# Rework of the DLRM interaction layout: duplicate vector slots and in-engine placement of the leftover pairs instead of DMA packing

A Trainium2 kernel in raw Bass, reviewed for correctness before it was run.

## The reference

~~~python
import numpy as np
import jax
import jax.numpy as jnp
def _softmax(x, axis=-1):
    return jax.nn.softmax(x, axis=axis)
def _gelu(x):
    return jax.nn.gelu(x, approximate=True)
def _silu(x):
    return jax.nn.silu(x)
def _sigmoid(x):
    return jax.nn.sigmoid(x)
def _layernorm(x, axis=-1, eps=1e-05):
    m = jnp.mean(x, axis=axis, keepdims=True)
    v = jnp.var(x, axis=axis, keepdims=True)
    return (x - m) / jnp.sqrt(v + eps)
def _scatter_add(tgt, idx, src, axis=0):
    return tgt.at[idx].add(src)
def _segment_sum(src, seg, n):
    return jax.ops.segment_sum(src, seg, n)
kernel_name = 'mk_dlrm_tower_d1_rec_r8_61515e'
def setup_inputs(seed: int=0):
    np.random.seed(seed)
    _w = jnp.asarray
    def _rec_inputs():
        import jax
        import jax.numpy as jnp
        _tk = jax.random.key(seed)
        ids = jnp.stack([jax.random.randint(jax.random.fold_in(_tk, 200 + f), (512,), 0, v, jnp.int32) for f, v in enumerate([1000, 1250, 125000, 12500, 1250, 1250, 1250, 1250, 1250, 1000, 1250, 12500, 1000, 1250, 12500, 12500, 1000, 1000, 12500, 1000, 12500, 12500, 1000, 12500, 1250, 1000])], axis=1)
        tbl_0 = 0.05 * jax.random.normal(jax.random.fold_in(_tk, 500 + 0), (1000, 128), jnp.float32)
        tbl_1 = 0.05 * jax.random.normal(jax.random.fold_in(_tk, 500 + 1), (1250, 128), jnp.float32)
        tbl_2 = 0.05 * jax.random.normal(jax.random.fold_in(_tk, 500 + 2), (125000, 128), jnp.float32)
        tbl_3 = 0.05 * jax.random.normal(jax.random.fold_in(_tk, 500 + 3), (12500, 128), jnp.float32)
        tbl_4 = 0.05 * jax.random.normal(jax.random.fold_in(_tk, 500 + 4), (1250, 128), jnp.float32)
        tbl_5 = 0.05 * jax.random.normal(jax.random.fold_in(_tk, 500 + 5), (1250, 128), jnp.float32)
        tbl_6 = 0.05 * jax.random.normal(jax.random.fold_in(_tk, 500 + 6), (1250, 128), jnp.float32)
        tbl_7 = 0.05 * jax.random.normal(jax.random.fold_in(_tk, 500 + 7), (1250, 128), jnp.float32)
        tbl_8 = 0.05 * jax.random.normal(jax.random.fold_in(_tk, 500 + 8), (1250, 128), jnp.float32)
        tbl_9 = 0.05 * jax.random.normal(jax.random.fold_in(_tk, 500 + 9), (1000, 128), jnp.float32)
        tbl_10 = 0.05 * jax.random.normal(jax.random.fold_in(_tk, 500 + 10), (1250, 128), jnp.float32)
        tbl_11 = 0.05 * jax.random.normal(jax.random.fold_in(_tk, 500 + 11), (12500, 128), jnp.float32)
        tbl_12 = 0.05 * jax.random.normal(jax.random.fold_in(_tk, 500 + 12), (1000, 128), jnp.float32)
        tbl_13 = 0.05 * jax.random.normal(jax.random.fold_in(_tk, 500 + 13), (1250, 128), jnp.float32)
        tbl_14 = 0.05 * jax.random.normal(jax.random.fold_in(_tk, 500 + 14), (12500, 128), jnp.float32)
        tbl_15 = 0.05 * jax.random.normal(jax.random.fold_in(_tk, 500 + 15), (12500, 128), jnp.float32)
        tbl_16 = 0.05 * jax.random.normal(jax.random.fold_in(_tk, 500 + 16), (1000, 128), jnp.float32)
        tbl_17 = 0.05 * jax.random.normal(jax.random.fold_in(_tk, 500 + 17), (1000, 128), jnp.float32)
        tbl_18 = 0.05 * jax.random.normal(jax.random.fold_in(_tk, 500 + 18), (12500, 128), jnp.float32)
        tbl_19 = 0.05 * jax.random.normal(jax.random.fold_in(_tk, 500 + 19), (1000, 128), jnp.float32)
        tbl_20 = 0.05 * jax.random.normal(jax.random.fold_in(_tk, 500 + 20), (12500, 128), jnp.float32)
        tbl_21 = 0.05 * jax.random.normal(jax.random.fold_in(_tk, 500 + 21), (12500, 128), jnp.float32)
        tbl_22 = 0.05 * jax.random.normal(jax.random.fold_in(_tk, 500 + 22), (1000, 128), jnp.float32)
        tbl_23 = 0.05 * jax.random.normal(jax.random.fold_in(_tk, 500 + 23), (12500, 128), jnp.float32)
        tbl_24 = 0.05 * jax.random.normal(jax.random.fold_in(_tk, 500 + 24), (1250, 128), jnp.float32)
        tbl_25 = 0.05 * jax.random.normal(jax.random.fold_in(_tk, 500 + 25), (1000, 128), jnp.float32)
        _rk = jax.random.fold_in(_tk, 7)
        r_dense_proj = -0.000520686 + 1.00062 * jax.random.normal(jax.random.fold_in(_rk, 101), (512, 128), jnp.float32)
        W_top1 = 0.0405887 * jax.random.normal(jax.random.fold_in(_tk, 801), (607, 512), jnp.float32)
        W_top2 = 0.0441942 * jax.random.normal(jax.random.fold_in(_tk, 802), (512, 256), jnp.float32)
        W_top3 = 0.0625 * jax.random.normal(jax.random.fold_in(_tk, 803), (256, 1), jnp.float32)
        b_top1 = jnp.zeros((512,), jnp.float32)
        b_top2 = jnp.zeros((256,), jnp.float32)
        return (r_dense_proj, ids, tbl_0, tbl_1, tbl_2, tbl_3, tbl_4, tbl_5, tbl_6, tbl_7, tbl_8, tbl_9, tbl_10, tbl_11, tbl_12, tbl_13, tbl_14, tbl_15, tbl_16, tbl_17, tbl_18, tbl_19, tbl_20, tbl_21, tbl_22, tbl_23, tbl_24, tbl_25, W_top1, b_top1, W_top2, b_top2, W_top3)
    r_dense_proj, ids, tbl_0, tbl_1, tbl_2, tbl_3, tbl_4, tbl_5, tbl_6, tbl_7, tbl_8, tbl_9, tbl_10, tbl_11, tbl_12, tbl_13, tbl_14, tbl_15, tbl_16, tbl_17, tbl_18, tbl_19, tbl_20, tbl_21, tbl_22, tbl_23, tbl_24, tbl_25, W_top1, b_top1, W_top2, b_top2, W_top3 = _rec_inputs()
    def _L0_rec_setup():
        import jax, jax.numpy as jnp
        import numpy as np
        key = jax.random.key(seed)
        k1, k2 = jax.random.split(key)
        B, N_SPARSE, D = (2048, 26, 128)
        dense_proj = jax.random.normal(k1, (B, D), dtype=jnp.float32)
        sparse_embs = jax.random.normal(k2, (B, N_SPARSE, D), dtype=jnp.float32)
        return {'dense_proj': dense_proj, 'sparse_embs': sparse_embs}
    _L0_rec_all = _L0_rec_setup()
    _L0_rec_in = {k: v for k, v in _L0_rec_all.items() if k in ()}
    del _L0_rec_all
    return {'r_dense_proj': r_dense_proj, 'ids': ids, 'tbl_0': tbl_0, 'tbl_1': tbl_1, 'tbl_2': tbl_2, 'tbl_3': tbl_3, 'tbl_4': tbl_4, 'tbl_5': tbl_5, 'tbl_6': tbl_6, 'tbl_7': tbl_7, 'tbl_8': tbl_8, 'tbl_9': tbl_9, 'tbl_10': tbl_10, 'tbl_11': tbl_11, 'tbl_12': tbl_12, 'tbl_13': tbl_13, 'tbl_14': tbl_14, 'tbl_15': tbl_15, 'tbl_16': tbl_16, 'tbl_17': tbl_17, 'tbl_18': tbl_18, 'tbl_19': tbl_19, 'tbl_20': tbl_20, 'tbl_21': tbl_21, 'tbl_22': tbl_22, 'tbl_23': tbl_23, 'tbl_24': tbl_24, 'tbl_25': tbl_25, 'W_top1': W_top1, 'b_top1': b_top1, 'W_top2': W_top2, 'b_top2': b_top2, 'W_top3': W_top3}
def reference(r_dense_proj, ids, tbl_0, tbl_1, tbl_2, tbl_3, tbl_4, tbl_5, tbl_6, tbl_7, tbl_8, tbl_9, tbl_10, tbl_11, tbl_12, tbl_13, tbl_14, tbl_15, tbl_16, tbl_17, tbl_18, tbl_19, tbl_20, tbl_21, tbl_22, tbl_23, tbl_24, tbl_25, W_top1, b_top1, W_top2, b_top2, W_top3):
    import jax
    import jax.numpy as jnp
    def _L0_rec_ref(dense_proj, sparse_embs):
        import jax, jax.numpy as jnp
        import numpy as np
        all_vecs = jnp.concatenate([dense_proj[:, None, :], sparse_embs], axis=1)
        n = all_vecs.shape[1]
        interactions = jnp.einsum('bnd,bmd->bnm', all_vecs, all_vecs)
        rows, cols = np.triu_indices(n, k=1)
        interact_flat = interactions[:, rows, cols]
        return jnp.concatenate([dense_proj, interact_flat], axis=1)
    e = jnp.stack([tbl_0[ids[:, 0]], tbl_1[ids[:, 1]], tbl_2[ids[:, 2]], tbl_3[ids[:, 3]], tbl_4[ids[:, 4]], tbl_5[ids[:, 5]], tbl_6[ids[:, 6]], tbl_7[ids[:, 7]], tbl_8[ids[:, 8]], tbl_9[ids[:, 9]], tbl_10[ids[:, 10]], tbl_11[ids[:, 11]], tbl_12[ids[:, 12]], tbl_13[ids[:, 13]], tbl_14[ids[:, 14]], tbl_15[ids[:, 15]], tbl_16[ids[:, 16]], tbl_17[ids[:, 17]], tbl_18[ids[:, 18]], tbl_19[ids[:, 19]], tbl_20[ids[:, 20]], tbl_21[ids[:, 21]], tbl_22[ids[:, 22]], tbl_23[ids[:, 23]], tbl_24[ids[:, 24]], tbl_25[ids[:, 25]]], axis=1)
    z = _L0_rec_ref(r_dense_proj, e)
    z = z.reshape(z.shape[0], -1)
    h = jnp.concatenate([z, r_dense_proj], axis=1)
    h = jnp.maximum(h @ W_top1 + b_top1, 0.0)
    h = jnp.maximum(h @ W_top2 + b_top2, 0.0)
    y = h @ W_top3
    return y
_drawn_inputs = setup_inputs
def setup_inputs(seed=0):
    import zlib
    import numpy as np
    out = dict(_drawn_inputs(seed))
    spreads = {'b_top1': (0.0, 0.1), 'b_top2': (0.0, 0.1)}
    factors = {}
    for name, (base, spread) in spreads.items():
        noise = np.random.default_rng([zlib.crc32(name.encode()), seed]).standard_normal(out[name].shape)
        drawn = base * np.exp(spread * noise) if base else spread * noise
        out[name] = jnp.asarray(drawn.astype(out[name].dtype))
    for name, factor in factors.items():
        out[name] = (out[name] * factor).astype(out[name].dtype)
    return out
~~~

## The kernel before

This version passed the check below.

~~~python
import concourse.bass as bass
from concourse import mybir
from contextlib import ExitStack
def dlrm_tower(nc, dense, ids, ids_t, tables, w1, b1, w2, b2, w3, y_out):
    fp32 = mybir.dt.float32
    bf16 = mybir.dt.bfloat16
    int32 = mybir.dt.int32
    ALU = mybir.AluOpType
    ACT = mybir.ActivationFunctionType
    P = 128
    B, D = dense.shape
    F = len(tables)
    NV = F + 1
    H1, H2 = w2.shape
    TILES = B // P
    OC1, OC2 = H1 // P, H2 // P
    PAIRS = NV * (NV - 1) // 2
    HOT = [17, 20, 23, 26]
    HOT_STEP = HOT[1] - HOT[0]
    ROWS = tables[HOT[0] - 1].shape[0]
    PC = 8
    RP = ROWS // PC
    assert all(tables[v - 1].shape[0] == ROWS for v in HOT) and RP * PC == ROWS and RP <= P and ROWS < 2 ** 15
    ORDER = [v for v in range(F, -1, -1) if v not in HOT]
    UNITS = [ORDER[i:i + 4] for i in range(0, len(ORDER), 4)]
    NU = len(UNITS)
    HEAD_UNITS = 4
    PAIR_UNITS = 2
    HEAD_AFTER = [[0], [1, 2], [3]] + [[] for _ in HOT[3:]]
    assert NU % PAIR_UNITS == 0
    def pair_columns(i):
        vs = [v for k in range(PAIR_UNITS * i, PAIR_UNITS * (i + 1)) for v in UNITS[k] if v > 0]
        return slice(min(vs) - 1, max(vs))
    SLOTS = 32
    QUAD = P // SLOTS
    CH = -(-NV // QUAD)
    PACKED = (CH + 1) // 2
    SPAN = 128
    RQ = 1024 // SPAN
    FILLS = P // QUAD // RQ
    FILLED = FILLS // 2
    DVE_SAMPLES, ACT_SAMPLES = (0, 1), (2, 3)
    def moved(c):
        return CH - c, QUAD * c + 1, NV - QUAD * c - 1
    for c in range(PACKED, CH):
        into, row, rows = moved(c)
        assert 0 < into < PACKED and rows <= QUAD * into + 1
    def pair_row(n, m):
        return D + n * NV - n * (n + 1) // 2 + m - n - 1
    ids_v = ids.rearrange("(t p) f -> t p f", p=P)
    dense_v = dense.rearrange("(t p) d -> t p d", p=P)
    ctx = ExitStack()
    with ctx:
        def sb(name, shape, dt=fp32):
            return ctx.enter_context(nc.sbuf_tensor(name, shape, dt))
        def pb(name, shape):
            return ctx.enter_context(nc.psum_tensor(name, shape, fp32))
        def sem(name):
            return ctx.enter_context(nc.semaphore(name))
        ident = sb("ident", [P, P])
        idx = sb("idx", [P, F], int32)
        vecs = sb("vecs", [P, NV, D])
        xT = sb("xT", [P, P, SLOTS])
        denseT = sb("denseT", [P, P])
        gram = sb("gram", [P, CH, P])
        w1p = sb("w1p", [P, PACKED, H1])
        w1d = sb("w1d", [P, 2, H1])
        w2s = sb("w2s", [P, OC1, H2])
        w3s = sb("w3s", [P, OC2])
        b1s = sb("b1s", [P, OC1])
        b2s = sb("b2s", [P, OC2])
        h1 = sb("h1", [P, OC1, P])
        h2 = sb("h2", [P, OC2, P])
        y_row = sb("y_row", [1, B])
        hot_ids = sb("hot_ids", [P, len(HOT), B], int32)
        hot_ids16 = sb("hot_ids16", [P, len(HOT), B], mybir.dt.int16)
        hot_table = sb("hot_table", [RP, len(HOT), PC, D])
        row_int = sb("row_int", [P, PC], int32)
        row_no = sb("row_no", [P, PC])
        hot_part = sb("hot_part", [RP, len(HOT), 3, PC, D], bf16)
        hot_left = sb("hot_left", [RP, 2, PC, D])
        one_hot = sb("one_hot", [RP, len(HOT), PC, B], bf16)
        zero = sb("zero", [P, 1])
        hotT = sb("hotT", [P, B, len(HOT)])
        ps_t = [pb(f"ps_t{i}", [P, 4, P]) for i in range(2)]
        ps_g = [pb(f"ps_g{i}", [P, RQ, SPAN]) for i in range(2)]
        ps_m = [pb(f"ps_m{i}", [P, 4, P]) for i in range(2)]
        ps_h1 = [ps_m[o // 2][:, o % 2, :] for o in range(OC1)]
        ps_h2 = [ps_g[o][:, 0, :] for o in range(OC2)]
        ps_y = ps_m[0][0:1, 2, :]
        ps_hot = [ps_g[j // 2][:, j % 2 * 4:j % 2 * 4 + 4, :].rearrange("p a b -> p (a b)") for j in range(len(HOT))]
        w1p_zeroed = sem("w1p_zeroed")
        xT_zeroed = sem("xT_zeroed")
        ident_zero = sem("ident_zero")
        ident_ready = sem("ident_ready")
        rows_counted = sem("rows_counted")
        row_no_ready = sem("row_no_ready")
        hot_ids16_ready = sem("hot_ids16_ready")
        idx_in = [sem(f"idx_in{i}") for i in range(NU // PAIR_UNITS)]
        dense_in = sem("dense_in")
        gathers_begun = sem("gathers_begun")
        gathered = [sem(f"gathered{k}") for k in range(NU)]
        hot_ids_in = [sem(f"hot_ids_in{j}") for j in range(len(HOT))]
        hot_table_in = [sem(f"hot_table_in{j}") for j in range(len(HOT))]
        part_hi = sem("part_hi")
        part_left = sem("part_left")
        part_mid = sem("part_mid")
        part_lo = sem("part_lo")
        zero_ready = sem("zero_ready")
        one_hot_ready = sem("one_hot_ready")
        hot_sums = sem("hot_sums")
        hot_moved = sem("hot_moved")
        hot_placed = sem("hot_placed")
        w1d_in = sem("w1d_in")
        w1d_added = sem("w1d_added")
        denseT_ready = sem("denseT_ready")
        w1p_in = sem("w1p_in")
        w2_in = sem("w2_in")
        bias_in = sem("bias_in")
        transposed = sem("transposed")
        xT_dve = sem("xT_dve")
        xT_act = sem("xT_act")
        dots = [sem(f"dots{r}") for r in range(2)]
        gram_dve = [sem(f"gram_dve{r}") for r in range(2)]
        gram_act = [sem(f"gram_act{r}") for r in range(2)]
        packed = sem("packed")
        h1_sums = [sem(f"h1_sums{i}") for i in range(2)]
        h1_dve = sem("h1_dve")
        h1_act = sem("h1_act")
        h2_sums = [sem(f"h2_sums{o}") for o in range(2)]
        h2_dve = sem("h2_dve")
        h2_act = sem("h2_act")
        y_sums = sem("y_sums")
        y_copied = sem("y_copied")
        y_stored = sem("y_stored")
        def evacuate_unit(copy, k):
            vs = UNITS[k]
            a = 0
            while a < len(vs):
                e = a + 1
                while e < len(vs) and vs[e] == vs[e - 1] - 1:
                    e += 1
                lo = len(vs) - e
                src = ps_t[k % 2][:, lo:lo + e - a, :].rearrange("p v b -> p b v")
                last = copy(xT[:, :, vs[e - 1]:vs[a] + 1], src)
                a = e
            return last
        def evacuate_gram(copy, i, samples):
            for s in samples:
                own = ps_g[i % 2][SLOTS * s:SLOTS * (s + 1), :, 0:QUAD * QUAD * CH]
                own = own.rearrange("p q (s c g) -> p s g c q", s=QUAD, g=QUAD)[:, s]
                for g in range(QUAD):
                    dst = gram[SLOTS * g:SLOTS * (g + 1), :, i * RQ * QUAD:(i + 1) * RQ * QUAD]
                    dst = dst.rearrange("p c (q s) -> p s c q", s=QUAD)[:, s]
                    last = copy(dst, own[:, g])
            return last
        def wait(eng, signal, value):
            if not isinstance(value, int) or value > 0:
                eng.wait_ge(signal, value)
        block = ctx.enter_context(nc.Block())
        @block.sync
        def _(sp):
            def load_idx(t, i):
                cols = pair_columns(i)
                sp.dma_start(idx[:, cols], ids_v[t][:, cols]).then_inc(idx_in[i], 16)
            def load_dense(t):
                sp.dma_start(vecs[:, 0, :], dense_v[t]).then_inc(dense_in, 16)
            load_idx(0, 0)
            for j, v in enumerate(HOT):
                sp.dma_start(hot_ids[:, j, :], ids_t[v - 1:v, :].to_broadcast([P, B])).then_inc(hot_ids_in[j], 16)
                sp.dma_start(hot_table[:, j, :, :], tables[v - 1].rearrange("(p c) d -> p c d", c=PC)
                             ).then_inc(hot_table_in[j], 16)
                if j == 0:
                    for i in range(1, NU // PAIR_UNITS):
                        load_idx(0, i)
            load_dense(0)
            sp.dma_start(w1d[:, 0, :], w1[0:D, :]).then_inc(w1d_in, 16)
            sp.dma_start(w1d[:, 1, :], w1[D + PAIRS:D + PAIRS + D, :]).then_inc(w1d_in, 16)
            with nc.allow_non_contiguous_dma(reason="biases and the last layer, once, under 2 KB each"):
                sp.dma_start(b1s[:, :], b1.rearrange("(c p) -> p c", p=P)).then_inc(bias_in, 16)
                sp.dma_start(b2s[:, :], b2.rearrange("(c p) -> p c", p=P)).then_inc(bias_in, 16)
                sp.dma_start(w2s[:, :, :], w2.rearrange("(c p) n -> p c n", p=P)).then_inc(w2_in, 16)
                sp.dma_start(w3s[:, :], w3.rearrange("(c p) o -> p (c o)", p=P)).then_inc(w2_in, 16)
            sp.wait_ge(w1p_zeroed, 1)
            for n in range(F):
                c, p0 = n // QUAD, n + 1
                if c >= PACKED:
                    into, row, _ = moved(c)
                    c, p0 = into, p0 - row
                p0 += SLOTS * (n % QUAD)
                sp.dma_start(w1p[p0:p0 + F - n, c, :],
                             w1[pair_row(n, n + 1):pair_row(n, F) + 1, :]).then_inc(w1p_in, 16)
            def pack(t):
                for r in range(2):
                    sp.wait_ge(gram_dve[r], FILLED * (t + 1))
                    sp.wait_ge(gram_act[r], FILLED * (t + 1))
                for c in range(PACKED, CH):
                    into, row, rows = moved(c)
                    for g in range(0, P, SLOTS):
                        sp.dma_start(gram[g:g + rows, into, :], gram[g + row:g + row + rows, c, :]
                                     ).then_inc(packed, 16)
            for t in range(1, TILES):
                for i in range(NU // PAIR_UNITS):
                    sp.wait_ge(transposed, NU * (t - 1) + PAIR_UNITS * (i + 1))
                    load_idx(t, i)
                load_dense(t)
                pack(t - 1)
            pack(TILES - 1)
            sp.wait_ge(y_copied, TILES)
            sp.dma_start(y_out.rearrange("b o -> o b"), y_row[:, :]).then_inc(y_stored, 16)
            sp.wait_ge(y_stored, 16)
        @block.gpsimd
        def _(pool):
            nc.gpsimd.memset(ident[:], 0.0).then_inc(ident_zero, 1)
            nc.gpsimd.iota(row_int[:], pattern=[[1, PC]], base=0, channel_multiplier=PC).then_inc(rows_counted, 1)
            pool.wait_ge(ident_zero, 1)
            nc.gpsimd.affine_select(out=ident[:], in_=ident[:], compare_op=ALU.not_equal, fill=1.0, base=0,
                                    pattern=[[-1, P]], channel_multiplier=1).then_inc(ident_ready, 1)
            def gather_tile(t):
                for k in range(NU):
                    if k % PAIR_UNITS == 0:
                        pool.wait_ge(idx_in[k // PAIR_UNITS], 16 * (t + 1))
                        pool.sem_inc(gathers_begun, 1)
                    for v in UNITS[k]:
                        if v > 0:
                            nc.gpsimd.indirect_dma_start(
                                vecs[:, v, :], None, tables[v - 1],
                                bass.IndirectOffsetOnAxis(ap=idx[:, v - 1:v].bitcast(mybir.dt.uint32), axis=0),
                            ).then_inc(gathered[k], 16)
            gather_tile(0)
            with pool.Fori(1, TILES) as t:
                gather_tile(t)
        @block.tensor
        def _(pe):
            xT_moved = [xT_dve, xT_act]
            def look_up(j):
                pe.wait_ge(one_hot_ready, j + 1)
                for i, part_ready in enumerate((part_hi, part_mid, part_lo)):
                    pe.wait_ge(part_ready, j + 1)
                    for c in range(PC):
                        last = nc.tensor.matmul(ps_hot[j], hot_part[:, j, i, c, :], one_hot[:, j, c, :],
                                                start=(i == 0 and c == 0), stop=(i == 2 and c == PC - 1))
                last.then_inc(hot_sums, 1)
            def transpose_unit(t, k):
                pe.wait_ge(gathered[k], 16 * len([v for v in UNITS[k] if v > 0]) * (t + 1))
                if 0 in UNITS[k]:
                    pe.wait_ge(dense_in, 16 * (t + 1))
                wait(pe, xT_moved[k % 2], (NU // 2) * t + k // 2)
                for i, v in enumerate(reversed(UNITS[k])):
                    last = nc.tensor.matmul(ps_t[k % 2][:, i, :], vecs[:, v, :], ident[:], start=True, stop=True,
                                            is_transpose=True)
                last.then_inc(transposed, 1)
            def dot_products(t):
                pe.wait_ge(xT_dve, (NU // 2) * (t + 1))
                pe.wait_ge(xT_act, (NU // 2) * (t + 1))
                pe.wait_ge(hot_placed, t + 1)
                for i in range(FILLS):
                    wait(pe, gram_dve[i % 2], FILLED * t + i // 2)
                    wait(pe, gram_act[i % 2], FILLED * t + i // 2)
                    for q in range(RQ):
                        b = (i * RQ + q) * QUAD
                        m = xT[:, b:b + QUAD, :].rearrange("p b s -> p (b s)")
                        n = xT[:, b:b + QUAD, 0:CH * QUAD]
                        last = nc.tensor.matmul(ps_g[i % 2][:, q, 0:QUAD * QUAD * CH], m, n, start=True, stop=True)
                    last.then_inc(dots[i % 2], 1)
            def h1_add(w, x, start=False, stop=False):
                for o in range(OC1):
                    last = nc.tensor.matmul(ps_h1[o], w[:, o * P:(o + 1) * P], x, start=start and o % 2 == 0,
                                            stop=stop and o % 2 == 1, skip_group_check=True)
                    if stop and o % 2 == 1:
                        last.then_inc(h1_sums[o // 2], 1)
            def layer1(t):
                pe.wait_ge(w1d_added, 1)
                wait(pe, y_copied, t)
                pe.wait_ge(denseT_ready, t + 1)
                h1_add(w1d[:, 0, :], denseT[:], start=True)
                pe.wait_ge(w1p_in, 16 * F)
                for r in range(2):
                    pe.wait_ge(gram_dve[r], FILLED * (t + 1))
                    pe.wait_ge(gram_act[r], FILLED * (t + 1))
                for c in range(PACKED):
                    if c == 1:
                        pe.wait_ge(packed, 16 * QUAD * (CH - PACKED) * (t + 1))
                    h1_add(w1p[:, c, :], gram[:, c, :], stop=(c == PACKED - 1))
            def layer2(t):
                pe.wait_ge(w2_in, 32)
                for c in range(OC1):
                    pe.wait_ge(h1_dve if c < 2 else h1_act, 2 * t + c % 2 + 1)
                    if c < 3:
                        for o in range(OC2):
                            nc.tensor.matmul(ps_h2[o], w2s[:, c, o * P:(o + 1) * P], h1[:, c, :],
                                             start=(c == 0), stop=False)
                    else:
                        for o in range(OC2):
                            nc.tensor.matmul(ps_h2[o], w2s[:, c, o * P:(o + 1) * P], h1[:, c, :], start=False,
                                             stop=True).then_inc(h2_sums[o], 1)
            def layer3(t):
                for c in range(OC2):
                    pe.wait_ge(h2_dve if c == 0 else h2_act, t + 1)
                    last = nc.tensor.matmul(ps_y, w3s[:, c:c + 1], h2[:, c, :], start=(c == 0), stop=(c == OC2 - 1))
                last.then_inc(y_sums, 1)
            def tile(t, then_next):
                for k in range(HEAD_UNITS, NU):
                    transpose_unit(t, k)
                dot_products(t)
                if then_next:
                    transpose_unit(t + 1, 0)
                    transpose_unit(t + 1, 1)
                layer1(t)
                if then_next:
                    transpose_unit(t + 1, 2)
                layer2(t)
                if then_next:
                    transpose_unit(t + 1, 3)
                layer3(t)
            pe.wait_ge(ident_ready, 1)
            for j in range(len(HOT)):
                look_up(j)
                for k in HEAD_AFTER[j]:
                    transpose_unit(0, k)
            tile(0, True)
            with pe.Fori(1, TILES - 1) as t:
                tile(t, True)
            tile(TILES - 1, False)
        @block.vector
        def _(dve):
            copy = nc.vector.tensor_copy
            def build_one_hot(j):
                dve.wait_ge(hot_ids_in[j], 16)
                copy(hot_ids16[:, j, :], hot_ids[:, j, :]).then_inc(hot_ids16_ready, 1)
                dve.wait_ge(hot_ids16_ready, j + 1)
                for c in range(PC):
                    last = nc.vector.tensor_scalar(one_hot[:, j, c, :], hot_ids16[0:RP, j, :], row_no[0:RP, c:c + 1],
                                                   None, ALU.is_equal)
                last.then_inc(one_hot_ready, 1)
            def take_hi(j):
                dve.wait_ge(part_hi, j + 1)
                nc.vector.tensor_tensor(hot_left[:, j % 2], hot_table[:, j], hot_part[:, j, 0],
                                        ALU.subtract).then_inc(part_left, 1)
            def take_mid(j):
                dve.wait_ge(part_mid, j + 1)
                nc.vector.tensor_tensor(hot_part[:, j, 2], hot_left[:, j % 2], hot_part[:, j, 1],
                                        ALU.subtract).then_inc(part_lo, 1)
            def move_units(t, first, end):
                for k in range(first, end):
                    if k % 2 == 0:
                        dve.wait_ge(transposed, NU * t + k + 1)
                        evacuate_unit(copy, k).then_inc(xT_dve, 1)
            def move_gram(t):
                for i in range(FILLS):
                    dve.wait_ge(dots[i % 2], FILLED * t + i // 2 + 1)
                    evacuate_gram(copy, i, DVE_SAMPLES).then_inc(gram_dve[i % 2], 1)
            def tile(t, then_next):
                move_units(t, HEAD_UNITS, NU)
                move_gram(t)
                if then_next:
                    move_units(t + 1, 0, 2)
                dve.wait_ge(h1_sums[0], t + 1)
                for o in range(2):
                    nc.vector.tensor_scalar(h1[:, o, :], ps_h1[o], b1s[:, o:o + 1], 0.0, ALU.add,
                                            ALU.max).then_inc(h1_dve, 1)
                if then_next:
                    move_units(t + 1, 2, 3)
                dve.wait_ge(h2_sums[0], t + 1)
                nc.vector.tensor_scalar(h2[:, 0, :], ps_h2[0], b2s[:, 0:1], 0.0, ALU.add, ALU.max).then_inc(h2_dve, 1)
                if then_next:
                    move_units(t + 1, 3, HEAD_UNITS)
                dve.wait_ge(y_sums, t + 1)
                copy(y_row[:, bass.ts(t, P)], ps_y).then_inc(y_copied, 1)
            nc.vector.memset(zero[:], 0.0).then_inc(zero_ready, 1)
            nc.vector.memset(xT[:, :, NV:SLOTS], 0.0).then_inc(xT_zeroed, 1)
            dve.wait_ge(rows_counted, 1)
            copy(row_no[:], row_int[:]).then_inc(row_no_ready, 1)
            dve.wait_ge(row_no_ready, 1)
            build_one_hot(0)
            take_hi(0)
            for j in range(len(HOT)):
                if j + 1 < len(HOT):
                    build_one_hot(j + 1)
                take_mid(j)
                if j + 1 < len(HOT):
                    take_hi(j + 1)
                if j > 0:
                    for k in HEAD_AFTER[j - 1]:
                        move_units(0, k, k + 1)
            dve.wait_ge(w1d_in, 32)
            nc.vector.tensor_tensor(w1d[:, 0, :], w1d[:, 0, :], w1d[:, 1, :], ALU.add).then_inc(w1d_added, 1)
            dve.wait_ge(bias_in, 32)
            tile(0, True)
            with dve.Fori(1, TILES - 1) as t:
                tile(t, True)
            tile(TILES - 1, False)
        @block.scalar
        def _(act):
            copy = nc.scalar.copy
            def place_hot(t):
                copy(xT[:, :, HOT[0]:HOT[-1] + 1:HOT_STEP], hotT[:, bass.ts(t, P), :]).then_inc(hot_placed, 1)
            def move_units(t, first, end):
                for k in range(first, end):
                    if k % 2 == 1:
                        act.wait_ge(transposed, NU * t + k + 1)
                        evacuate_unit(copy, k).then_inc(xT_act, 1)
                        if k == NU - 1:
                            copy(denseT[:], ps_t[k % 2][:, 0, :]).then_inc(denseT_ready, 1)
            def move_gram(t):
                for i in range(FILLS):
                    act.wait_ge(dots[i % 2], FILLED * t + i // 2 + 1)
                    evacuate_gram(copy, i, ACT_SAMPLES).then_inc(gram_act[i % 2], 1)
            def tile(t, then_next):
                move_units(t, HEAD_UNITS, NU)
                move_gram(t)
                if then_next:
                    move_units(t + 1, 0, 2)
                act.wait_ge(h1_sums[1], t + 1)
                for o in range(2, OC1):
                    nc.scalar.activation(h1[:, o, :], ps_h1[o], ACT.Relu, bias=b1s[:, o:o + 1]).then_inc(h1_act, 1)
                if then_next:
                    move_units(t + 1, 2, 3)
                act.wait_ge(h2_sums[1], t + 1)
                nc.scalar.activation(h2[:, 1, :], ps_h2[1], ACT.Relu, bias=b2s[:, 1:2]).then_inc(h2_act, 1)
                if then_next:
                    move_units(t + 1, 3, HEAD_UNITS)
                    place_hot(t + 1)
            def round_hi(j):
                act.wait_ge(hot_table_in[j], 16)
                copy(hot_part[:, j, 0], hot_table[:, j]).then_inc(part_hi, 1)
            def round_mid(j):
                act.wait_ge(part_left, j + 1)
                copy(hot_part[:, j, 1], hot_left[:, j % 2]).then_inc(part_mid, 1)
            act.wait_ge(zero_ready, 1)
            copy(w1p[:], zero[:].unsqueeze(2).to_broadcast([P, PACKED, H1])).then_inc(w1p_zeroed, 1)
            round_hi(0)
            round_mid(0)
            round_hi(1)
            act.wait_ge(xT_zeroed, 1)
            for j in range(len(HOT)):
                if j + 1 < len(HOT):
                    round_mid(j + 1)
                if j + 2 < len(HOT):
                    round_hi(j + 2)
                act.wait_ge(hot_sums, j + 1)
                copy(hotT[:, :, j], ps_hot[j]).then_inc(hot_moved, 1)
                for k in HEAD_AFTER[j]:
                    move_units(0, k, k + 1)
            act.wait_ge(hot_moved, len(HOT))
            place_hot(0)
            act.wait_ge(bias_in, 32)
            tile(0, True)
            with act.Fori(1, TILES - 1) as t:
                tile(t, True)
            tile(TILES - 1, False)
def kernel(**inputs):
    import numpy as np
    import concourse.bacc as bacc
    from concourse.bass_utils import run_bass_kernel_spmd
    nc = bacc.Bacc("TRN2", target_bir_lowering=False, num_devices=1)
    fields = inputs["ids"].shape[1]
    names = ["r_dense_proj", "ids"] + [f"tbl_{i}" for i in range(fields)]
    names += ["W_top1", "b_top1", "W_top2", "b_top2", "W_top3"]
    arrays, aps = {}, {}
    for name in names:
        a = np.ascontiguousarray(inputs[name])
        arrays[f"in_{name}"] = a
        aps[name] = nc.dram_tensor(f"in_{name}", a.shape, mybir.dt.from_np(a.dtype), kind="ExternalInput").ap()
    arrays["in_ids_t"] = np.ascontiguousarray(np.asarray(inputs["ids"]).T)
    ids_t = nc.dram_tensor("in_ids_t", arrays["in_ids_t"].shape, mybir.dt.from_np(arrays["in_ids_t"].dtype),
                           kind="ExternalInput").ap()
    batch = inputs["ids"].shape[0]
    y = nc.dram_tensor("y", (batch, 1), mybir.dt.float32, kind="ExternalOutput").ap()
    dlrm_tower(nc, aps["r_dense_proj"], aps["ids"], ids_t, [aps[f"tbl_{i}"] for i in range(fields)],
               aps["W_top1"], aps["b_top1"], aps["W_top2"], aps["b_top2"], aps["W_top3"], y)
    result = run_bass_kernel_spmd(nc, [arrays], core_ids=[0])
    return result.results[0]["y"]
~~~

## The change

The pairwise dot products of 27 vectors used to fill seven chunks, and small SBUF-to-SBUF DMAs folded the sparse chunks into four before layer 1. This version uses six full chunks for rows 0 to 23. It keeps copies of vectors 25 and 26 in slots 0 and 1 of each sample, so the three pairs of rows 24 and 25 land at the start of a quadrant. VectorE and ScalarE then copy them straight from PSUM into unused places of the last chunk. The DMA packing and its semaphore go away, and the moving operand shrinks from 28 to 26 columns per sample.

~~~diff
--- before.py
+++ after.py
@@ -14,10 +14,10 @@
     H1, H2 = w2.shape
     TILES = B // P
     OC1, OC2 = H1 // P, H2 // P
     PAIRS = NV * (NV - 1) // 2
-    HOT = [17, 20, 23, 26]
-    HOT_STEP = HOT[1] - HOT[0]
+    HOT_RUNS = [range(17, 27, 3)]
+    HOT = [v for run in HOT_RUNS for v in run]
     ROWS = tables[HOT[0] - 1].shape[0]
     PC = 8
     RP = ROWS // PC
     assert all(tables[v - 1].shape[0] == ROWS for v in HOT) and RP * PC == ROWS and RP <= P and ROWS < 2 ** 15
@@ -26,26 +26,24 @@
     NU = len(UNITS)
     HEAD_UNITS = 4
     PAIR_UNITS = 2
     HEAD_AFTER = [[0], [1, 2], [3]] + [[] for _ in HOT[3:]]
-    assert NU % PAIR_UNITS == 0
+    assert NU % PAIR_UNITS == 0 and F - 1 in UNITS[0] and F in HOT
     def pair_columns(i):
         vs = [v for k in range(PAIR_UNITS * i, PAIR_UNITS * (i + 1)) for v in UNITS[k] if v > 0]
         return slice(min(vs) - 1, max(vs))
     SLOTS = 32
+    COPIES = 2
     QUAD = P // SLOTS
-    CH = -(-NV // QUAD)
-    PACKED = (CH + 1) // 2
+    CH = NV // QUAD
+    COLS = NV - 1
+    LEFT_OVER = range(CH * QUAD, COLS)
+    assert len(LEFT_OVER) == COPIES
     SPAN = 128
     RQ = 1024 // SPAN
     FILLS = P // QUAD // RQ
     FILLED = FILLS // 2
     DVE_SAMPLES, ACT_SAMPLES = (0, 1), (2, 3)
-    def moved(c):
-        return CH - c, QUAD * c + 1, NV - QUAD * c - 1
-    for c in range(PACKED, CH):
-        into, row, rows = moved(c)
-        assert 0 < into < PACKED and rows <= QUAD * into + 1
     def pair_row(n, m):
         return D + n * NV - n * (n + 1) // 2 + m - n - 1
     ids_v = ids.rearrange("(t p) f -> t p f", p=P)
     dense_v = dense.rearrange("(t p) d -> t p d", p=P)
@@ -62,9 +60,9 @@
         vecs = sb("vecs", [P, NV, D])
         xT = sb("xT", [P, P, SLOTS])
         denseT = sb("denseT", [P, P])
         gram = sb("gram", [P, CH, P])
-        w1p = sb("w1p", [P, PACKED, H1])
+        w1p = sb("w1p", [P, CH, H1])
         w1d = sb("w1d", [P, 2, H1])
         w2s = sb("w2s", [P, OC1, H2])
         w3s = sb("w3s", [P, OC2])
         b1s = sb("b1s", [P, OC1])
@@ -87,9 +85,10 @@
         ps_m = [pb(f"ps_m{i}", [P, 4, P]) for i in range(2)]
         ps_h1 = [ps_m[o // 2][:, o % 2, :] for o in range(OC1)]
         ps_h2 = [ps_g[o][:, 0, :] for o in range(OC2)]
         ps_y = ps_m[0][0:1, 2, :]
-        ps_hot = [ps_g[j // 2][:, j % 2 * 4:j % 2 * 4 + 4, :].rearrange("p a b -> p (a b)") for j in range(len(HOT))]
+        ps_hot = [bank.rearrange("p a b -> p (a b)") for bank in
+                  (ps_g[0][:, 0:4, :], ps_g[0][:, 4:8, :], ps_g[1][:, 0:4, :], ps_g[1][:, 4:8, :], ps_m[0][:, :, :])]
         w1p_zeroed = sem("w1p_zeroed")
         xT_zeroed = sem("xT_zeroed")
         ident_zero = sem("ident_zero")
         ident_ready = sem("ident_ready")
@@ -110,8 +109,9 @@
         one_hot_ready = sem("one_hot_ready")
         hot_sums = sem("hot_sums")
         hot_moved = sem("hot_moved")
         hot_placed = sem("hot_placed")
+        copies_placed = sem("copies_placed")
         w1d_in = sem("w1d_in")
         w1d_added = sem("w1d_added")
         denseT_ready = sem("denseT_ready")
         w1p_in = sem("w1p_in")
@@ -122,9 +122,10 @@
         xT_act = sem("xT_act")
         dots = [sem(f"dots{r}") for r in range(2)]
         gram_dve = [sem(f"gram_dve{r}") for r in range(2)]
         gram_act = [sem(f"gram_act{r}") for r in range(2)]
-        packed = sem("packed")
+        over_dve = [sem(f"over_dve{r}") for r in range(2)]
+        over_act = [sem(f"over_act{r}") for r in range(2)]
         h1_sums = [sem(f"h1_sums{i}") for i in range(2)]
         h1_dve = sem("h1_dve")
         h1_act = sem("h1_act")
         h2_sums = [sem(f"h2_sums{o}") for o in range(2)]
@@ -141,19 +142,26 @@
                 while e < len(vs) and vs[e] == vs[e - 1] - 1:
                     e += 1
                 lo = len(vs) - e
                 src = ps_t[k % 2][:, lo:lo + e - a, :].rearrange("p v b -> p b v")
-                last = copy(xT[:, :, vs[e - 1]:vs[a] + 1], src)
+                last = copy(xT[:, :, COPIES + vs[e - 1]:COPIES + vs[a] + 1], src)
                 a = e
             return last
         def evacuate_gram(copy, i, samples):
             for s in samples:
-                own = ps_g[i % 2][SLOTS * s:SLOTS * (s + 1), :, 0:QUAD * QUAD * CH]
-                own = own.rearrange("p q (s c g) -> p s g c q", s=QUAD, g=QUAD)[:, s]
+                own = ps_g[i % 2][SLOTS * s:SLOTS * (s + 1), :, s * COLS:s * COLS + QUAD * CH]
+                own = own.rearrange("p q (c g) -> p g c q", g=QUAD)
                 for g in range(QUAD):
                     dst = gram[SLOTS * g:SLOTS * (g + 1), :, i * RQ * QUAD:(i + 1) * RQ * QUAD]
                     dst = dst.rearrange("p c (q s) -> p s c q", s=QUAD)[:, s]
                     last = copy(dst, own[:, g])
+            return last
+        def evacuate_over(copy, i, samples):
+            for s in samples:
+                for g, n in enumerate(LEFT_OVER):
+                    dst = gram[SLOTS * g:SLOTS * g + COPIES, CH - 1, i * RQ * QUAD:(i + 1) * RQ * QUAD]
+                    dst = dst.rearrange("p (q s) -> p s q", s=QUAD)[:, s]
+                    last = copy(dst, ps_g[i % 2][SLOTS * s:SLOTS * s + COPIES, :, s * COLS + n])
             return last
         def wait(eng, signal, value):
             if not isinstance(value, int) or value > 0:
                 eng.wait_ge(signal, value)
@@ -181,32 +189,18 @@
                 sp.dma_start(b2s[:, :], b2.rearrange("(c p) -> p c", p=P)).then_inc(bias_in, 16)
                 sp.dma_start(w2s[:, :, :], w2.rearrange("(c p) n -> p c n", p=P)).then_inc(w2_in, 16)
                 sp.dma_start(w3s[:, :], w3.rearrange("(c p) o -> p (c o)", p=P)).then_inc(w2_in, 16)
             sp.wait_ge(w1p_zeroed, 1)
-            for n in range(F):
-                c, p0 = n // QUAD, n + 1
-                if c >= PACKED:
-                    into, row, _ = moved(c)
-                    c, p0 = into, p0 - row
-                p0 += SLOTS * (n % QUAD)
+            for n in range(COLS):
+                c, slot = (CH - 1, n - LEFT_OVER[0]) if n in LEFT_OVER else (n // QUAD, COPIES + n + 1)
+                p0 = SLOTS * (n % QUAD) + slot
                 sp.dma_start(w1p[p0:p0 + F - n, c, :],
                              w1[pair_row(n, n + 1):pair_row(n, F) + 1, :]).then_inc(w1p_in, 16)
-            def pack(t):
-                for r in range(2):
-                    sp.wait_ge(gram_dve[r], FILLED * (t + 1))
-                    sp.wait_ge(gram_act[r], FILLED * (t + 1))
-                for c in range(PACKED, CH):
-                    into, row, rows = moved(c)
-                    for g in range(0, P, SLOTS):
-                        sp.dma_start(gram[g:g + rows, into, :], gram[g + row:g + row + rows, c, :]
-                                     ).then_inc(packed, 16)
             for t in range(1, TILES):
                 for i in range(NU // PAIR_UNITS):
                     sp.wait_ge(transposed, NU * (t - 1) + PAIR_UNITS * (i + 1))
                     load_idx(t, i)
                 load_dense(t)
-                pack(t - 1)
-            pack(TILES - 1)
             sp.wait_ge(y_copied, TILES)
             sp.dma_start(y_out.rearrange("b o -> o b"), y_row[:, :]).then_inc(y_stored, 16)
             sp.wait_ge(y_stored, 16)
         @block.gpsimd
@@ -252,17 +246,17 @@
                 last.then_inc(transposed, 1)
             def dot_products(t):
                 pe.wait_ge(xT_dve, (NU // 2) * (t + 1))
                 pe.wait_ge(xT_act, (NU // 2) * (t + 1))
-                pe.wait_ge(hot_placed, t + 1)
+                pe.wait_ge(copies_placed, t + 1)
                 for i in range(FILLS):
-                    wait(pe, gram_dve[i % 2], FILLED * t + i // 2)
-                    wait(pe, gram_act[i % 2], FILLED * t + i // 2)
+                    wait(pe, over_dve[i % 2], FILLED * t + i // 2)
+                    wait(pe, over_act[i % 2], FILLED * t + i // 2)
                     for q in range(RQ):
                         b = (i * RQ + q) * QUAD
                         m = xT[:, b:b + QUAD, :].rearrange("p b s -> p (b s)")
-                        n = xT[:, b:b + QUAD, 0:CH * QUAD]
-                        last = nc.tensor.matmul(ps_g[i % 2][:, q, 0:QUAD * QUAD * CH], m, n, start=True, stop=True)
+                        n = xT[:, b:b + QUAD, COPIES:COPIES + COLS]
+                        last = nc.tensor.matmul(ps_g[i % 2][:, q, 0:QUAD * COLS], m, n, start=True, stop=True)
                     last.then_inc(dots[i % 2], 1)
             def h1_add(w, x, start=False, stop=False):
                 for o in range(OC1):
                     last = nc.tensor.matmul(ps_h1[o], w[:, o * P:(o + 1) * P], x, start=start and o % 2 == 0,
@@ -273,16 +267,18 @@
                 pe.wait_ge(w1d_added, 1)
                 wait(pe, y_copied, t)
                 pe.wait_ge(denseT_ready, t + 1)
                 h1_add(w1d[:, 0, :], denseT[:], start=True)
-                pe.wait_ge(w1p_in, 16 * F)
+                pe.wait_ge(w1p_in, 16 * COLS)
                 for r in range(2):
                     pe.wait_ge(gram_dve[r], FILLED * (t + 1))
                     pe.wait_ge(gram_act[r], FILLED * (t + 1))
-                for c in range(PACKED):
-                    if c == 1:
-                        pe.wait_ge(packed, 16 * QUAD * (CH - PACKED) * (t + 1))
-                    h1_add(w1p[:, c, :], gram[:, c, :], stop=(c == PACKED - 1))
+                for c in range(CH):
+                    if c == CH - 1:
+                        for r in range(2):
+                            pe.wait_ge(over_dve[r], FILLED * (t + 1))
+                            pe.wait_ge(over_act[r], FILLED * (t + 1))
+                    h1_add(w1p[:, c, :], gram[:, c, :], stop=(c == CH - 1))
             def layer2(t):
                 pe.wait_ge(w2_in, 32)
                 for c in range(OC1):
                     pe.wait_ge(h1_dve if c < 2 else h1_act, 2 * t + c % 2 + 1)
@@ -349,8 +345,10 @@
             def move_gram(t):
                 for i in range(FILLS):
                     dve.wait_ge(dots[i % 2], FILLED * t + i // 2 + 1)
                     evacuate_gram(copy, i, DVE_SAMPLES).then_inc(gram_dve[i % 2], 1)
+                    dve.wait_ge(gram_dve[i % 2], FILLED * t + i // 2 + 1)
+                    evacuate_over(copy, i, DVE_SAMPLES).then_inc(over_dve[i % 2], 1)
             def tile(t, then_next):
                 move_units(t, HEAD_UNITS, NU)
                 move_gram(t)
                 if then_next:
@@ -367,9 +365,9 @@
                     move_units(t + 1, 3, HEAD_UNITS)
                 dve.wait_ge(y_sums, t + 1)
                 copy(y_row[:, bass.ts(t, P)], ps_y).then_inc(y_copied, 1)
             nc.vector.memset(zero[:], 0.0).then_inc(zero_ready, 1)
-            nc.vector.memset(xT[:, :, NV:SLOTS], 0.0).then_inc(xT_zeroed, 1)
+            nc.vector.memset(xT[:, :, COPIES + NV:SLOTS], 0.0).then_inc(xT_zeroed, 1)
             dve.wait_ge(rows_counted, 1)
             copy(row_no[:], row_int[:]).then_inc(row_no_ready, 1)
             dve.wait_ge(row_no_ready, 1)
             build_one_hot(0)
@@ -393,9 +391,16 @@
         @block.scalar
         def _(act):
             copy = nc.scalar.copy
             def place_hot(t):
-                copy(xT[:, :, HOT[0]:HOT[-1] + 1:HOT_STEP], hotT[:, bass.ts(t, P), :]).then_inc(hot_placed, 1)
+                j = 0
+                for run in HOT_RUNS:
+                    slots = xT[:, :, COPIES + run[0]:COPIES + run[-1] + 1:run.step]
+                    copy(slots, hotT[:, bass.ts(t, P), j:j + len(run)]).then_inc(hot_placed, 1)
+                    j += len(run)
+                act.wait_ge(hot_placed, len(HOT_RUNS) * (t + 1))
+                act.wait_ge(xT_dve, (NU // 2) * t + 1)
+                copy(xT[:, :, 0:COPIES], xT[:, :, NV:NV + COPIES]).then_inc(copies_placed, 1)
             def move_units(t, first, end):
                 for k in range(first, end):
                     if k % 2 == 1:
                         act.wait_ge(transposed, NU * t + k + 1)
@@ -405,8 +410,10 @@
             def move_gram(t):
                 for i in range(FILLS):
                     act.wait_ge(dots[i % 2], FILLED * t + i // 2 + 1)
                     evacuate_gram(copy, i, ACT_SAMPLES).then_inc(gram_act[i % 2], 1)
+                    act.wait_ge(gram_act[i % 2], FILLED * t + i // 2 + 1)
+                    evacuate_over(copy, i, ACT_SAMPLES).then_inc(over_act[i % 2], 1)
             def tile(t, then_next):
                 move_units(t, HEAD_UNITS, NU)
                 move_gram(t)
                 if then_next:
@@ -427,9 +434,9 @@
             def round_mid(j):
                 act.wait_ge(part_left, j + 1)
                 copy(hot_part[:, j, 1], hot_left[:, j % 2]).then_inc(part_mid, 1)
             act.wait_ge(zero_ready, 1)
-            copy(w1p[:], zero[:].unsqueeze(2).to_broadcast([P, PACKED, H1])).then_inc(w1p_zeroed, 1)
+            copy(w1p[:], zero[:].unsqueeze(2).to_broadcast([P, CH, H1])).then_inc(w1p_zeroed, 1)
             round_hi(0)
             round_mid(0)
             round_hi(1)
             act.wait_ge(xT_zeroed, 1)
~~~

## The check

The check is the build for the chip, then a run in the instruction-level simulator with its race detector on. The run must end, and the outputs must be finite and agree with the reference within bounds. The ways it can end:

A. it passes
B. a data race: two accesses to the same memory (SBUF, PSUM or DRAM) that nothing orders, a PSUM bank conflict among them
C. a semaphore race: a wait that different increments can meet, or an increment or clear that is not ordered with a wait and can change what the wait sees
D. deadlock or hang: instructions wait on each other for ever, whether the build finds the cycle, the simulator stops, or the run times out
E. NaN or inf turns up in an output or on the way
F. wrong values: finite, but they differ from the reference by more than the check allows
G. a read of memory that was never written or still holds another tile's data, or an access out of bounds
H. the build refuses the kernel: no space, an operand or instruction that the hardware rules do not allow, or a check of the builder such as low-precision accumulation
I. the chip stops the program with an error

## The review, before the run

Constants: NV = 27, CH = 6, COLS = 26, LEFT_OVER = 24, 25, FILLS = 4, FILLED = 2, NU = 6, TILES = 4. UNITS[0] is [25, 24, 22, 21] and HOT is 17, 20, 23, 26, so the new asserts hold.

**Slots of `xT`.** Vector v sits in slot v + 2, which is 2 to 28. The memset covers 29 to 31, and the copies fill 0 and 1 from slots 27 and 28, which are vectors 25 and 26. All 32 slots are written before the first product. The hot slice is 19, 22, 25, 28, four slots for four columns of `hotT`.

**Copy of the two slots, the place that deserves the least trust.**
- Slot 28 comes from ScalarE's own previous copy, covered by the wait on `hot_placed`.
- Slot 27 comes from VectorE's unit 0. VectorE increments `xT_dve` three times per tile and unit 0 is the first, so `(NU // 2) * t + 1` is the exact count.
- In the prologue VectorE moves unit 0 without needing `place_hot`, so there is no cycle.
- Overwriting slots 0 and 1 for tile t+1 follows ScalarE's waits on all `dots` of tile t.
- Unit 0 of the following tile rewrites slot 27 only after a transpose. PE issues that after a `dot_products` that waited on `copies_placed`.

**Product layout.** `n` is slots 2 to 27, so PSUM columns are s·26 + n, at most 103 of the 104 written. `evacuate_gram` puts row n = 4c + g in `gram[32g + slot, c]`. `evacuate_over` writes (25,24) and (26,24) to partitions 0 and 1, and (25,25) and (26,25) to partitions 32 and 33, all in chunk 5.

**Weights.** For n < 24 the rows go to slots n+3 to 28, which match vectors n+1 to 26. For n = 24, p0 = 0 with 2 rows; for n = 25, p0 = 33 with 1 row. `pair_row(25, 26)` is 478, the last pair row. In chunk 5 the regular rows start at slot 23, so nothing overlaps. Every other weight is zero, and the `gram` values there are finite. There are 26 DMAs, which matches `16 * COLS`.

**`gram`.** The second write to partitions 0, 1, 32, 33 is by the same engine for the same samples, behind `dve.wait_ge(gram_dve[i % 2], FILLED * t + i // 2 + 1)` or its ScalarE twin. PE reads chunks 0 to 4 after the `gram_*` waits and chunk 5 only after `over_*` reach 2(t+1). The next tile's writes wait on `dots`, which PE raises after layer 1.

**`ps_g`.**
- PE refills after `over_dve` and `over_act` reach 2t + i//2. Each is raised after both evacuations of that fill, twice per tile and parity.
- `ps_h2` shares these banks and is written after the chunk-5 waits. The next products follow the `h2_*` waits in layer 3.
- `ps_hot` is drained before `copies_placed`.
- VectorE reads quadrants 0 and 1 and ScalarE reads 2 and 3, including the two-partition reads. By the Trainium skill's PSUM page, different quadrants of one bank do not collide.

**`denseT` and `ps_t`.** The `denseT` copy follows the `xT_act` increment. The next PE write of that bank follows the `over_act` waits inside `dot_products`, which come after that copy in ScalarE's order.

**SP without packing.** `load_idx` and `load_dense` still wait on `transposed`, and the final store waits on `y_copied`. Packing supplied no other ordering.

**Deadlock.** PE at fill 2 needs fill 0 evacuated, which needs only `dots[0]`. The new self-waits follow their own increments.

**Build and space.** SBUF is about 160 KiB per partition against about 208 usable. PSUM stays at 8 banks and semaphores number about 66. No reference to `PACKED`, `moved`, `packed` or `HOT_STEP` remains. The fifth `ps_hot` view is unused. Partition starts are 0, 32, 64 or 96.

**Numerics.** The products and layer 1 stay fp32. The sum is regrouped over seven accumulating matmuls with the same bank-start idiom.

Chances: A 91%, B 3%, C 1%, D 1%, E 0.5%, F 1.5%, G 0.5%, H 1.5%, I 0%.

Forecast: A.

## The result

The version passed the check.

## Why

No earlier attempt and no run with a part removed is shown. The pass confirms the version as a whole; the reasons below come from the code.

**The slot copy.** `copy(xT[:, :, 0:COPIES], xT[:, :, NV:NV + COPIES])` reads slots 27 and 28, the homes of vectors 25 and 26.
- Slot 28 is written by the preceding ScalarE copy, and `act.wait_ge(hot_placed, len(HOT_RUNS) * (t + 1))` orders the two.
- Slot 27 is written by VectorE's evacuation of unit 0, `[25, 24, 22, 21]`. VectorE handles the even units, three per tile, so unit 0 of tile t raises `xT_dve` to 3t + 1. The code waits for `(NU // 2) * t + 1`.
- The same order also holds through PE: the transpose of unit 2 of tile t waits for `xT_dve` at 3t + 1, PE transposes unit 3 after it, and ScalarE has waited for the transpose of unit 3 before it calls `place_hot(t)`. The new wait states the dependence directly, but by the code it is not the sole thing that orders slot 27 (no run without it is shown).
- `copies_placed` rises once in the prologue and three times through `tile(t, True)`, so it reaches 4. PE waits for 1 to 4.
- Tile t+1 overwrites slots 0 and 1 only after ScalarE has waited for every `dots` of tile t.

**PSUM refill.** A bank set is now read twice, and PE waits on the later reader: `wait(pe, over_dve[i % 2], FILLED * t + i // 2)` and its ScalarE twin. Left on `gram_dve` and `gram_act`, fill 2 could overwrite columns 24 and 25 of each sample while `evacuate_over` still read them (not run). VectorE reads quadrants 0 and 1, and ScalarE 2 and 3. The Trainium skill's page "PSUM — Partial Sum Buffer" reports that different quadrants of one bank may be accessed together.

**The double write in chunk 5.** Partitions 0, 1, 32 and 33 first receive unused products from `evacuate_gram`, then the three leftover pairs and, at partition 32, the unused product of vector 25 with itself. Both writes for a sample come from one engine, with `dve.wait_ge(gram_dve[i % 2], FILLED * t + i // 2 + 1)` or its ScalarE counterpart between them. PE reads chunk 5 only after every `over_*` reaches 2(t + 1). The next tile's writes wait on `dots`, which PE raises after layer 1.

**Indices.** The moving operand holds vectors 0 to 25, so sample s starts at column 26s and the last column is 103. Both evacuations use `s * COLS`; a stride of 24 would have read other samples' products (not run). Row 24 takes weights at partitions 0 and 1. Row 25 takes one weight at 33, which holds the product of 26 and 25. At partition 32 that weight would multiply vector 25 with itself (not run). The regular weights of chunk 5 begin at slot 23, so nothing collides, and all other weights are zero.

**No cycle.** In every tile but the last, PE transposes unit 0 of tile t+1 after `dot_products(t)`. VectorE moves it after `move_gram(t)`, and ScalarE then copies the slots. PE asks for `copies_placed` only in the next `dot_products`.

**Dropped packing.** The removed DMAs only read and wrote `gram`. SP's index and dense loads keep their own `transposed` waits.

No run shows which new waits are strictly needed, the margin to the bounds, or whether the kernel became faster.

## On a chip

The pass rests on the simulator alone; no chip run or timing is shown. The plan still relies on VectorE and ScalarE reading different quadrants of one PSUM bank at the same time, which the skill's PSUM page measured as clean on trn2, though not for this kernel.

## The review in hindsight

The forecast was right. The deciding step was to take the new hazards one at a time with counts: "unit 0 is the first, so `(NU // 2) * t + 1` is the exact count", followed by the refill wait moving to `over_*` and the placement of the three leftover pairs against their weights.

Two steps were thinner than the rest. The deadlock check followed the new `xT_dve` wait only in the prologue; the steady trips also need the order of unit 0 between `dot_products(t)` and the next one, which the code gives. The review also took one increment on the last of eight copies in `evacuate_gram` to cover all eight without saying that this relies on the engine's in-order execution. Neither changed the outcome.

## What to carry to other kernels

When a buffer gains a second reader, check that the refill waits for both reads: on the later reader's semaphore where one engine does both in order, as here, and otherwise on each reader's semaphore or on a signal that is itself ordered after both reads, as `transposed` is for slot 27. Check also that the consumer of a twice-written region waits for the second write. When data moves to a new layout, follow one ordinary element and each special one through stationary slot, PSUM column, destination partition and weight row with real numbers. For a wait on a partial count of another engine's progress, list that engine's increments per trip and confirm that the count names the write that is needed.
